# A change to a kernel

A Trainium2 kernel in Tile for eight cores. Each change is traced through the code before it is run; then its result is given, and at the end why.

## The inputs

From the reference program:

~~~python
kernel_name = 'mk_adaln_ffn_d1_seqx_r4_6548fc'
~~~

The reference program's inputs, by name, type and shape, before any split over the cores:

~~~text
x: bfloat16 [2, 1024, 256]
cond_512: bfloat16 [2, 128]
L0_cond_W_dec: bfloat16 [128, 7710]
L0_cond_b_dec: bfloat16 [7710]
L0_cond_V: bfloat16 [30, 256]
L0_ffn_gate_w: bfloat16 [8, 256]
L0_ffn_lb_bias: bfloat16 [8]
L0_ffn_w1: bfloat16 [8, 256, 256]
L0_ffn_w2: bfloat16 [8, 256, 256]
L0_ffn_cfc: bfloat16 [256, 256]
L0_ffn_cproj: bfloat16 [256, 256]
~~~

## The kernel

This version passes the check below.

~~~python
from concourse import bass, mybir
from concourse.kernels.custom_comms.operand import DstId, remote_transfer
from concourse.libnrt import PhysicalAddress, get_dma_mask_from_physical, logical_to_physical_core_id
F32 = mybir.dt.float32
BF = mybir.dt.bfloat16
ALU = mybir.AluOpType
ACTF = mybir.ActivationFunctionType
ENG = mybir.EngineType
N_CORES = 8
ALL = ("core_a", "core_b", "hbm")
def input_shard_spec():
    return {
        "x": ("core_a", ("core_b", "hbm"), None),
        "L0_ffn_w1": (ALL, None, None),
        "L0_ffn_w2": (ALL, None, None),
        "L0_ffn_cfc": (ALL, None),
        "L0_ffn_cproj": (ALL, None),
    }
def _phys(arm, rank):
    return logical_to_physical_core_id(arm.logical - arm.logical % N_CORES + rank, arm.node_id_4 & 1, trn_type="TRN2")
def _engines(arm, src, dst):
    return get_dma_mask_from_physical(_phys(arm, src), _phys(arm, dst))
def _routes(arm, ranks, per):
    me, taken, found = arm.pa.phys, 0, {}
    todo = [(bin(get_dma_mask_from_physical(me, _phys(arm, d))).count("1"), d) for d in ranks]
    for _, d in sorted(todo):
        ph = _phys(arm, d)
        free = get_dma_mask_from_physical(me, ph) & ~taken
        mask = sum(1 << e for e in [e for e in range(16) if free >> e & 1][:per])
        taken |= mask
        pa = PhysicalAddress.from_phys(ph)
        found[d] = (DstId(rid=pa.rid, pnc=pa.pnc), mask)
    return found
def kernel(tc, ins, outs):
    nc = tc.nc
    x, cond, W, bdec, V = ins["x"], ins["cond_512"], ins["L0_cond_W_dec"], ins["L0_cond_b_dec"], ins["L0_cond_V"]
    gw, lb, w1, w2 = ins["L0_ffn_gate_w"], ins["L0_ffn_lb_bias"], ins["L0_ffn_w1"], ins["L0_ffn_w2"]
    cfc, cproj = ins["L0_ffn_cfc"], ins["L0_ffn_cproj"]
    out = outs[0]
    with tc.sbuf_pool(name="sb", bufs=1) as sb, tc.psum_pool(name="ps", bufs=1) as ps:
        def T(shape, name, dt=BF):
            return sb.tile(shape, dt, name=name)
        def P(shape, name, tag, dt=F32):
            return ps.tile(shape, dt, name=name, tag=tag)
        mm, tp = nc.tensor.matmul, nc.tensor.transpose
        vcopy, acopy = nc.vector.tensor_copy, nc.scalar.copy
        Ud = T([128, 2, 32], "Ud", F32)
        Ad = T([128, 2, 256], "Ad")
        Ash = T([32, 256], "Ash")
        wd0 = T([128, 8, 256], "wd0")
        wd1 = T([128, 8, 256], "wd1")
        cpd = T([128, 8, 64], "cpd")
        og = T([128, 2, 8, 256], "og")
        Wt = T([128, 960], "Wt")
        muT = T([128, 2], "muT")
        mown = T([128, 1], "mown")
        V_ = T([30, 256], "V_")
        gwn = T([8, 256], "gwn")
        w1n = T([128, 2, 256], "w1n")
        w2n = T([128, 2, 256], "w2n")
        cpn = T([32, 256], "cpn")
        xn = T([128, 2, 256], "xn")
        cfn = T([32, 256], "cfn")
        Wl = T([128, 32], "Wl")
        bdl = T([128, 32], "bdl")
        bd = T([128, 2, 32], "bd")
        Ut = T([128, 2, 32], "Ut", F32)
        lb17 = T([128, 17], "lb17")
        one = T([128, 1], "one")
        ident = T([128, 128], "ident")
        dz = T([128, 512], "dz")
        Uf = T([128, 8, 32], "Uf", F32)
        Uh = T([128, 2, 32], "Uh")
        Ul = T([128, 2, 32], "Ul")
        e30 = T([128, 32], "e30")
        VT = T([128, 2, 40], "VT")
        sg = T([128, 2, 9], "sg", F32)
        pe = T([128, 2, 8], "pe", F32)
        rd = T([128, 2, 1], "rd", F32)
        with tc.manual_schedule(engines={ENG.SP, ENG.Activation, ENG.Pool, ENG.DVE}):
            nc.vector.memset(dz[:], 0.0)
            nc.vector.memset(ident[:], 0.0)
            nc.vector.memset(bd[:], 0.0)
            nc.vector.memset(Wl[:], 0.0)
            nc.vector.memset(bdl[:], 0.0)
            nc.vector.memset(bdl[0:1, 30:31], 1.0)
            nc.scalar.preload_act_table_set("natural_log_exp_and_others")
            for arm in tc.SwitchCoreId([ENG.SP]):
                r = arm.logical % N_CORES
                nc.sync.dma_start(out=Wt[:], in_=W[:, r * 960:(r + 1) * 960])
            nc.scalar.dma_start(out=muT[:], in_=cond.rearrange("b m -> m b"))
            nc.sync.dma_start(out=xn[:], in_=x[0].rearrange("(t p) d -> p t d", p=128))
            nc.scalar.dma_start(out=V_[:], in_=V[:, :])
            nc.sync.dma_start(out=w2n[:], in_=w2[0].rearrange("(t p) h -> p t h", p=128))
            nc.sync.dma_start(out=w1n[:], in_=w1[0].rearrange("(t p) d -> p t d", p=128))
            for arm in tc.SwitchCoreId([ENG.SP]):
                b = arm.logical % N_CORES // 4
                nc.sync.dma_start(out=mown[:], in_=cond[b:b + 1, :].rearrange("b m -> m b"))
            nc.sync.dma_start(out=cfn[:], in_=cfc[:, :])
            nc.vector.memset(lb17[:], 0.0)
            nc.vector.memset(lb17[0:1, 16:17], 1e30)
            nc.sync.dma_start(out=lb17[0:1, 8:16], in_=lb[:].unsqueeze(0))
            nc.gpsimd.dma_start(out=gwn[:], in_=gw[:, :])
            nc.gpsimd.affine_select(out=ident[:], in_=ident[:], pattern=[[-1, 128]], compare_op=ALU.not_equal, fill=1.0, base=0, channel_multiplier=1)
            nc.gpsimd.dma_start(out=bd[:, :, 0:30], in_=bdec[0:7680].rearrange("(p t k) -> p t k", p=128, t=2))
            nc.gpsimd.dma_start(out=Wl[:, 0:30], in_=W[:, 7680:7710])
            nc.gpsimd.dma_start(out=bdl[0:1, 0:30], in_=bdec[7680:7710].unsqueeze(0))
            nc.gpsimd.dma_start(out=cpn[:], in_=cproj[:, :])
            nc.vector.memset(Uf[:], 0.0)
            nc.vector.memset(e30[:], 0.0)
            nc.vector.memset(e30[0:1, 30:31], 1.0)
            nc.vector.memset(one[:], 1.0)
            nc.vector.memset(VT[:], 0.0)
            nc.vector.memset(sg[:], 1e-6)
        ob = T([128, 2, 256], "ob")
        w1T = T([128, 2, 256], "w1T")
        cfT = T([128, 2, 32], "cfT")
        cpT = T([128, 2, 32], "cpT")
        As = T([32, 256], "As")
        Ss = T([32, 32], "Ss")
        ws0 = T([128, 256], "ws0")
        ws1 = T([128, 256], "ws1")
        xT = T([128, 2, 256], "xT")
        GT = T([32, 17], "GT", F32)
        z = T([128, 256], "z", F32)
        zb = T([32, 256], "zb")
        top = T([128, 2, 8], "top", F32)
        wt = T([128, 2, 10], "wt", F32)
        lw = T([128, 2, 10], "lw", F32)
        cap = T([128, 2, 9], "cap", F32)
        dg = T([128, 2, 128], "dg")
        sx = T([128, 2, 8, 32], "sx")
        zs = T([128, 2, 256], "zs")
        rsh = T([128, 2, 256], "rsh")
        hsh = T([128, 2, 256], "hsh")
        mu32 = T([128, 2, 16], "mu32")
        with tc.manual_schedule(engines={ENG.PE, ENG.DVE, ENG.Activation, ENG.Pool}):
            serial = iter(range(99))
            def dummy(n, tag, cols=256):
                pd = P([128, 512], f"pd{next(serial)}", tag)
                for _ in range(n):
                    mm(pd[:, 0:cols], lhsT=dz[:, 0:128], rhs=dz[:, 0:cols], start=True, stop=True)
            def turned(dst, src, b):
                for a in range(2):
                    mm(dst[:, a * 128:(a + 1) * 128], lhsT=src[:, a, b], rhs=ident[:], start=True, stop=True)
            halves = slice(0, 128), slice(128, 256)
            dummy(12, "po1")
            vcopy(mu32[:], muT[:].unsqueeze(2).to_broadcast([128, 2, 16]))
            psU = [P([128, 120], f"psU{half}", ("m0", "m1")[half]) for half in range(2)]
            for half, copy in enumerate((vcopy, acopy)):
                for j in range(4):
                    mm(psU[half][32 * j:32 * j + 32], lhsT=mu32[:].rearrange("m b c -> m (b c)"), rhs=Wt[:, 240 * j + 120 * half:240 * j + 120 * half + 120], start=True, stop=True, tile_position=(0, 32 * j))
                copy(Uf[:, 4 * half:4 * half + 4, 0:30], psU[half][:].rearrange("p (i k) -> p i k", k=30))
            for t, copy in enumerate((vcopy, acopy)):
                px = P([128, 256], f"px{t}", ("h0", "h1")[t])
                for a in range(2):
                    mm(px[:, halves[a]], lhsT=xn[:, a, t::2], rhs=ident[:], start=True, stop=True)
                copy(xT[:, t], px[:])
            p20 = P([128, 256], "pw20", "h2")
            turned(p20, w2n, halves[0])
            acopy(ws0[:], p20[:])
            psV = P([128, 2, 40], "psV", "m0", BF)
            for t in range(2):
                tp(psV[:, t, 0:30], V_[:, halves[t]], ident[0:30, 0:30])
                tp(psV[:, t, 32:40], gwn[:, halves[t]], ident[0:8, 0:8])
            vcopy(VT[:, :, 0:30], psV[:, :, 0:30])
            vcopy(VT[:, :, 32:40], psV[:, :, 32:40])
            pw1 = [P([128, 256], f"pw1{b}", ("h3", "h0")[b]) for b in range(2)]
            for b in range(2):
                turned(pw1[b], w1n, halves[b])
                acopy(w1T[:, b], pw1[b][:])
            pcf = P([128, 2, 32], "pcf", "h1")
            for b in range(2):
                mm(pcf[:, b, :], lhsT=cfn[:, halves[b]], rhs=ident[0:32, 0:32], start=True, stop=True)
            with tc.collective(replica_groups=[list(range(8))], shared_outs=[Ud[:], Ad[:], Ash[:], wd0[:], wd1[:], cpd[:]], sems=6) as cc:
                i0 = cc.remote_dma_broadcast_einops(
                    Ud[:], Uf[0::4],
                    remote_sem=cc.sems[0], rearrange="R (j s) (p t) k -> s (R j p) t k", sizes={"t": 2, "j": 4})
                cc.wait_inc(cc.sems[0], i0, acquire=[Ud[:]])
                i2 = []
                i2.append(cc.remote_dma_broadcast_einops(wd0[:], ws0[:], remote_sem=cc.sems[1], local_sem=cc.sems[5], repeat="R p f -> S p R f"))
                nc.vector.tensor_tensor(out=Uh[:], in0=Ud[:], in1=bd[:], op=ALU.add)
                vcopy(cfT[:], pcf[:])
                nc.gpsimd.tensor_tensor(out=Ut[:], in0=Ud[:], in1=bd[:], op=ALU.add)
                nc.vector.tensor_tensor(out=Ul[:], in0=Ut[:], in1=Uh[:], op=ALU.subtract)
                psZ = [P([128, 128], f"psZ{n}", ("m1", "po0")[n]) for n in range(2)]
                def zpart(u, rhs, **how):
                    for n in range(2):
                        for j in range(4):
                            mm(psZ[n][32 * j:32 * j + 32], lhsT=u, rhs=rhs(n), start=how.get("start", False), stop=how.get("stop", False), tile_position=(0, 32 * j))
                for t in range(2):
                    zpart(Uh[:, t], lambda n: xT[:, t, halves[n]], start=(t == 0))
                zpart(Wl[:], lambda n: mown[:].to_broadcast([128, 128]))
                zpart(bdl[:], lambda n: one[:].to_broadcast([128, 128]))
                for t in range(2):
                    zpart(Ul[:, t], lambda n: xT[:, t, halves[n]], stop=(t == 1))
                vcopy(z[:, 0:128], psZ[0][:])
                psG = P([32, 17], "psG", "m0")
                mm(psG[:], lhsT=e30[:], rhs=lb17[:], start=True, stop=False, skip_group_check=True)
                for t in range(2):
                    mm(psG[:, 0:16], lhsT=VT[:, t, 0:32], rhs=VT[:, t, 32:40].unsqueeze(1).to_broadcast([128, 2, 8]), start=False, stop=(t == 1), skip_group_check=True)
                acopy(GT[:], psG[:])
                acopy(z[:, 128:256], psZ[1][:])
                psA = P([32, 256], "psA", "po1")
                for t in range(2):
                    mm(psA[:], lhsT=VT[:, t, 0:32], rhs=w1T[:, t, :], start=(t == 0), stop=(t == 1))
                acopy(As[:], psA[:])
                psS = P([32, 32], "psS", "h3")
                for t in range(2):
                    mm(psS[:], lhsT=VT[:, t, 0:32], rhs=cfT[:, t, :], start=(t == 0), stop=(t == 1))
                vcopy(Ss[:], psS[:])
                p21 = P([128, 256], "pw21", "h0")
                turned(p21, w2n, halves[1])
                vcopy(ws1[:], p21[:])
                psL = [P([128, 17], f"psL{t}", ("h1", "h2")[t]) for t in range(2)]
                for t in range(2):
                    mm(psL[t][:], lhsT=z[0:32, t * 128:(t + 1) * 128], rhs=GT[:], start=True, stop=True)
                    nc.scalar.activation(out=pe[:, t, 0:8], in_=psL[t][:, 0:8], func=ACTF.Exp, scale=-1.0)
                pcp = P([128, 2, 32], "pcp", "m1")
                for b in range(2):
                    mm(pcp[:, b, :], lhsT=cpn[:, halves[b]], rhs=ident[0:32, 0:32], start=True, stop=True)
                acopy(cpT[:], pcp[:])
                po0, po1 = P([128, 256], "po0", "po0"), [P([128, 160], "po10", "po1"), None]
                def residual(dst, cols, t):
                    mm(dst[:], lhsT=ident[:], rhs=xn[:, t, cols], start=True, stop=False, skip_group_check=True)
                residual(po0, slice(0, 256), 0)
                cuts = slice(0, 160), slice(160, 256)
                residual(po1[0], cuts[0], 1)
                def idle(n):
                    for _ in range(n):
                        mm(po1[0][:], lhsT=dz[:, 0:128], rhs=dz[:, 0:160], start=False, stop=False, skip_group_check=True)
                idle(6)
                for arm in tc.SwitchCoreId([ENG.Pool]):
                    r = arm.logical % N_CORES
                    cc.remote_dma_fused([
                        remote_transfer(dst_ids=[to], dma_engine_mask=mask, remote_sem=cc.sems[2].sem, src=As[:], dst=Ad[32 * (r % 4):32 * (r % 4) + 32, r // 4, :])
                        for to, mask in _routes(arm, range(N_CORES), 2).values()], local_sem=cc.sems[5])
                i3 = cc.remote_dma_broadcast_einops(Ash[:].rearrange("p (r f) -> p r f", r=8), Ss[:], remote_sem=cc.sems[3], local_sem=cc.sems[5], repeat="R p f -> S p R f")
                i2.append(cc.remote_dma_broadcast_einops(wd1[:], ws1[:], remote_sem=cc.sems[4], local_sem=cc.sems[5], repeat="R p f -> S p R f"))
                nc.gpsimd.tensor_copy(zb[:], z[0:32, :])
                i4 = cc.remote_dma_broadcast_einops(cpd[:], cpT[:].rearrange("p b c -> p (b c)"), remote_sem=cc.sems[4], repeat="R p f -> S p R f")
                cc.wait_inc(cc.sems[3], i3, acquire=[Ash[:]])
                cc.wait_inc(cc.sems[2], 16, acquire=[Ad[:]])
                psh = [P([128, 256], f"psh{h}", ("h0", "h3")[h]) for h in range(2)]
                for h in range(2):
                    mm(psh[h][:], lhsT=Ash[:, halves[h]], rhs=zb[:], start=True, stop=True)
                idle(6)
                vts, vstt, vrec = nc.vector.tensor_scalar, nc.vector.scalar_tensor_tensor, nc.vector.reciprocal
                chain = [
                    lambda t: nc.vector.max(out=top[:, t, :], in_=psL[t][:, 8:16]),
                    lambda t: vts(out=cap[:, t, :], in0=psL[t][:, 8:17], scalar1=top[:, t, 1:2], scalar2=1e-30, op0=ALU.is_ge, op1=ALU.max),
                    lambda t: vts(out=pe[:, t, 0:8], in0=pe[:, t, 0:8], scalar1=1e30, scalar2=1.0, op0=ALU.min, op1=ALU.add),
                    lambda t: vrec(out=sg[:, t, 0:8], in_=pe[:, t, 0:8]),
                    lambda t: vstt(out=wt[:, t, 0:9], in0=sg[:, t, :], scalar=1.0, in1=cap[:, t, :], op0=ALU.mult, op1=ALU.min, accum_out=wt[:, t, 9:10]),
                ]
                for i, t in ((2, 0), (0, 0), (3, 0), (1, 0), (2, 1), (0, 1), (4, 0), (3, 1), (1, 1), (4, 1)):
                    chain[i](t)
                experts = slice(0, 4), slice(4, 8)
                def root(t, g):
                    nc.scalar.activation(out=sx[:, t, experts[g], :], in_=lw[:, t, experts[g]].unsqueeze(2).to_broadcast([128, 4, 32]), func=ACTF.Exp, scale=0.5)
                def vrelu(u):
                    vts(out=u[0], in0=u[1][:], scalar1=0.0, scalar2=None, op0=ALU.max)
                def arelu(u):
                    nc.scalar.activation(out=u[0], in_=u[1][:], func=ACTF.Relu)
                def diagonal(t):
                    vts(out=dg[:, t, :], in0=ident[:], scalar1=rd[:, t, :], scalar2=None, op0=ALU.mult)
                for t in range(2):
                    nc.scalar.activation(out=lw[:, t, :], in_=wt[:, t, :], func=ACTF.Ln)
                    if t == 1:
                        arelu((rsh[:, 1], psh[1]))
                    nc.scalar.activation(out=rd[:, t, :], in_=lw[:, t, 9:10], func=ACTF.Exp, scale=-0.5)
                    for g in range(2):
                        root(t, g)
                    if t == 0:
                        diagonal(0)
                        vrelu((rsh[:, 0], psh[0]))
                cc.wait_inc(cc.sems[1], i2[0], acquire=[wd0[:]])
                cc.wait_inc(cc.sems[4], i2[1] + i4, acquire=[wd1[:], cpd[:]])
                cc.wait_inc(cc.sems[5], 64, acquire_for_writing=[ws0[:], As[:], Ss[:], ws1[:]])
            def weight(t, gs, tag):
                psB = P([128, len(gs), 128], f"psB{t}{gs[0]}", tag)
                for i, g in enumerate(gs):
                    mm(psB[:, i, :], lhsT=sx[:, t, experts[g], :].rearrange("p j k -> p (j k)"), rhs=dg[:, t, :], start=True, stop=True)
                return psB
            def scale(t, gs, psB):
                nc.vector.tensor_tensor(out=zs[:, gs[0]:gs[0] + len(gs), halves[t]], in0=psB[:], in1=z[:, halves[t]].unsqueeze(1).to_broadcast([128, len(gs), 128]), op=ALU.mult)
            rr, hd = T([128, 2, 4, 2, 2, 128], "rr"), T([128, 2, 4, 2, 2, 128], "hd")
            def layer1(t, gs, tags):
                ph = [P([128, len(gs), 2, 128], f"ph{t}{gs[0]}{j}", tags[j]) for j in range(4)]
                for i, g in enumerate(gs):
                    for h in range(2):
                        for j in range(4):
                            mm(ph[j][:, i, h, :], lhsT=Ad[32 * j:32 * j + 32, g, halves[h]], rhs=zs[32 * j:32 * j + 32, g, halves[t]], start=True, stop=True)
                return [(rr[:, t, j, gs[0]:gs[0] + len(gs)], ph[j], hd[:, t, j, gs[0]:gs[0] + len(gs)]) for j in range(4)]
            def square(u, eng=nc.vector):
                eng.tensor_tensor(out=u[2], in0=u[0], in1=u[0], op=ALU.mult)
            def layer2(dst, cols, t, g, j, last=False):
                for h in range(2):
                    mm(dst[:], lhsT=hd[:, t, j, g, h, :], rhs=(wd0, wd1)[h][:, 4 * g + j, cols], start=False, stop=(last and h == 1), skip_group_check=True)
            def shared2(dst, slots, t):
                for h in range(2):
                    mm(dst[:], lhsT=hsh[:, h, halves[t]], rhs=cpd[:, slots, 32 * h:32 * h + 32], start=False, stop=False, skip_group_check=True)
            whole = slice(0, 256)
            pB0, pB1 = weight(0, [0], "m0"), weight(0, [1], "m1")
            idle(5)
            scale(0, [0], pB0)
            scale(0, [1], pB1)
            diagonal(1)
            nc.vector.tensor_tensor(out=hsh[:], in0=rsh[:], in1=rsh[:], op=ALU.mult)
            ua = layer1(0, [0], ["h0", "h1", "h2", "h3"])
            pB2 = weight(1, [0, 1], "m0")
            scale(1, [0, 1], pB2)
            for j in range(4):
                arelu(ua[j])
                square(ua[j])
            shared2(po0, slice(0, 8), 0)
            ub = layer1(0, [1], ["m1", "h0", "h1", "m0"])
            for j in range(3):
                arelu(ub[j])
            square(ub[0])
            vrelu(ub[3])
            for j in (1, 2, 3):
                square(ub[j])
            for j in range(2):
                layer2(po0, whole, 0, 0, j)
            uc = layer1(1, [0, 1], ["h2", "h3", "m1", "h0"])
            arelu(uc[0])
            square(uc[0], nc.gpsimd)
            vrelu(uc[3])
            arelu(uc[1])
            arelu(uc[2])
            for j in (3, 1, 2):
                square(uc[j])
            for j in (2, 3):
                layer2(po0, whole, 0, 0, j)
            for j in range(4):
                layer2(po0, whole, 0, 1, j, j == 3)
            po1[1] = P([128, 96], "po11", "h1")
            residual(po1[1], cuts[1], 1)
            shared2(po1[0], slice(0, 5), 1)
            shared2(po1[1], slice(5, 8), 1)
            acopy(ob[:, 0, :], po0[:])
            for half in range(2):
                for j in (3, 1, 0, 2):
                    for g in range(2):
                        layer2(po1[half], cuts[half], 1, g, j, j == 2 and g == 1)
                acopy(ob[:, 1, cuts[half]], po1[half][:])
        sends = [(0, 0, 64, whole), (0, 64, 128, whole), (1, 0, 128, cuts[0]), (1, 0, 48, cuts[1]), (1, 48, 96, cuts[1]), (1, 96, 128, cuts[1])]
        with tc.collective(replica_groups=[list(range(8))], shared_outs=[og[:]], sems=len(sends)) as cc:
            for arm in tc.SwitchCoreId([ENG.Pool, ENG.SP]):
                r = arm.logical % N_CORES
                if r:
                    pa = PhysicalAddress.from_phys(_phys(arm, 0))
                    for i, (t, lo, hi, cols) in enumerate(sends):
                        cc.remote_dma(og[lo:hi, t, r, cols], ob[lo:hi, t, cols], remote_sem=cc.sems[i], pid=pa.pnc, routing_id=pa.rid, dma_engine_mask=_engines(arm, r, 0))
                else:
                    total = sum(bin(_engines(arm, s, 0)).count("1") for s in range(1, N_CORES))
                    to = out.rearrange("b (r t p) d -> t p (b r) d", r=4, p=128)
                    cc.wait_entry_barrier(synchronizes=[og[:]])
                    with tc.manual_schedule(engines={ENG.SP}):
                        for i, (t, lo, hi, cols) in enumerate(sends):
                            if i in (0, 2):
                                nc.sync.dma_start(out=to[t, :, 0, :], in_=ob[:, t, :])
                            cc.wait_inc(cc.sems[i], total, acquire=[og[lo:hi, t, :, cols]])
                            if cols != cuts[0]:
                                nc.sync.dma_start(out=to[t, lo:hi, 1:8, :], in_=og[lo:hi, t, 1:8])
~~~

## The check

Each version is built for the chip and then run in the instruction-level simulator with its race detector on. The run must end, and the outputs must be finite and agree with the reference within bounds. A version can fail by a data race, a semaphore race, a deadlock, NaN or inf, wrong values, a read of memory that it has not written, or a refusal by the build. The simulator fills memory that was never written with NaN and refuses most reads of bytes that still belong to an earlier tile. Tile gives a tile its slot at its first write; tiles of one tag take their slots in the order in which the code first writes them, while other ready work may be reordered; a deadlock over slots is found when the kernel is built. The race detector takes semaphore waits and drains, with what follows from them, as order. Queue order serves between TensorE's matmuls and transposes, except in the row-tile case below; on another engine it does not order a compute instruction's write after an earlier compute instruction's read, whatever the distance. It also counts as data races, when nothing orders them, two engines on one PSUM bank and 32-partition quadrant, reads included; two matmuls from different row tiles of one tiling mode into one bank and quadrant; and two Pool instructions in which different Q7 cores both read or both write the same 16 partitions, the cores being counted from each operand's start partition. A wait on an engine's compute instruction covers its earlier compute instructions. Most reads of SBUF or PSUM bytes last written under another tensor's name are refused, padding included.

## Change 1, to the kernel above

~~~diff
--- before.py
+++ after.py
@@ -131,7 +131,7 @@
         dg = T([128, 2, 128], "dg")
         sx = T([128, 2, 8, 32], "sx")
         zs = T([128, 2, 256], "zs")
-        rsh = T([128, 2, 256], "rsh")
+        rsh = T([128, 256], "rsh")
         hsh = T([128, 2, 256], "hsh")
         mu32 = T([128, 2, 16], "mu32")
         with tc.manual_schedule(engines={ENG.PE, ENG.DVE, ENG.Activation, ENG.Pool}):
@@ -258,22 +258,18 @@
                 experts = slice(0, 4), slice(4, 8)
                 def root(t, g):
                     nc.scalar.activation(out=sx[:, t, experts[g], :], in_=lw[:, t, experts[g]].unsqueeze(2).to_broadcast([128, 4, 32]), func=ACTF.Exp, scale=0.5)
-                def vrelu(u):
-                    vts(out=u[0], in0=u[1][:], scalar1=0.0, scalar2=None, op0=ALU.max)
-                def arelu(u):
-                    nc.scalar.activation(out=u[0], in_=u[1][:], func=ACTF.Relu)
                 def diagonal(t):
                     vts(out=dg[:, t, :], in0=ident[:], scalar1=rd[:, t, :], scalar2=None, op0=ALU.mult)
                 for t in range(2):
                     nc.scalar.activation(out=lw[:, t, :], in_=wt[:, t, :], func=ACTF.Ln)
                     if t == 1:
-                        arelu((rsh[:, 1], psh[1]))
+                        nc.scalar.activation(out=rsh[:], in_=psh[1][:], func=ACTF.Relu)
                     nc.scalar.activation(out=rd[:, t, :], in_=lw[:, t, 9:10], func=ACTF.Exp, scale=-0.5)
                     for g in range(2):
                         root(t, g)
                     if t == 0:
                         diagonal(0)
-                        vrelu((rsh[:, 0], psh[0]))
+                        vstt(out=hsh[:, 0], in0=psh[0][:], scalar=0.0, in1=psh[0][:], op0=ALU.max, op1=ALU.mult)
                 cc.wait_inc(cc.sems[1], i2[0], acquire=[wd0[:]])
                 cc.wait_inc(cc.sems[4], i2[1] + i4, acquire=[wd1[:], cpd[:]])
                 cc.wait_inc(cc.sems[5], 64, acquire_for_writing=[ws0[:], As[:], Ss[:], ws1[:]])
@@ -285,15 +281,18 @@
             def scale(t, gs, psB):
                 nc.vector.tensor_tensor(out=zs[:, gs[0]:gs[0] + len(gs), halves[t]], in0=psB[:], in1=z[:, halves[t]].unsqueeze(1).to_broadcast([128, len(gs), 128]), op=ALU.mult)
             rr, hd = T([128, 2, 4, 2, 2, 128], "rr"), T([128, 2, 4, 2, 2, 128], "hd")
-            def layer1(t, gs, tags):
-                ph = [P([128, len(gs), 2, 128], f"ph{t}{gs[0]}{j}", tags[j]) for j in range(4)]
-                for i, g in enumerate(gs):
-                    for h in range(2):
-                        for j in range(4):
-                            mm(ph[j][:, i, h, :], lhsT=Ad[32 * j:32 * j + 32, g, halves[h]], rhs=zs[32 * j:32 * j + 32, g, halves[t]], start=True, stop=True)
-                return [(rr[:, t, j, gs[0]:gs[0] + len(gs)], ph[j], hd[:, t, j, gs[0]:gs[0] + len(gs)]) for j in range(4)]
+            def layer1(t, g, ph):
+                for h in range(2):
+                    for j in range(4):
+                        mm(ph[j][:, g, h, :], lhsT=Ad[32 * j:32 * j + 32, g, halves[h]], rhs=zs[32 * j:32 * j + 32, g, halves[t]], start=True, stop=True)
+            def unit(t, ph, j, gs=slice(0, 2)):
+                return rr[:, t, j, gs], ph[j][:, gs], hd[:, t, j, gs]
+            def prelu(u):
+                nc.scalar.activation(out=u[0], in_=u[1], func=ACTF.Relu)
             def square(u, eng=nc.vector):
                 eng.tensor_tensor(out=u[2], in0=u[0], in1=u[0], op=ALU.mult)
+            def both(u):
+                vstt(out=u[2], in0=u[1], scalar=0.0, in1=u[1], op0=ALU.max, op1=ALU.mult)
             def layer2(dst, cols, t, g, j, last=False):
                 for h in range(2):
                     mm(dst[:], lhsT=hd[:, t, j, g, h, :], rhs=(wd0, wd1)[h][:, 4 * g + j, cols], start=False, stop=(last and h == 1), skip_group_check=True)
@@ -301,43 +300,46 @@
                 for h in range(2):
                     mm(dst[:], lhsT=hsh[:, h, halves[t]], rhs=cpd[:, slots, 32 * h:32 * h + 32], start=False, stop=False, skip_group_check=True)
             whole = slice(0, 256)
+            g0, g1 = slice(0, 1), slice(1, 2)
             pB0, pB1 = weight(0, [0], "m0"), weight(0, [1], "m1")
             idle(5)
             scale(0, [0], pB0)
             scale(0, [1], pB1)
             diagonal(1)
-            nc.vector.tensor_tensor(out=hsh[:], in0=rsh[:], in1=rsh[:], op=ALU.mult)
-            ua = layer1(0, [0], ["h0", "h1", "h2", "h3"])
+            nc.vector.tensor_tensor(out=hsh[:, 1], in0=rsh[:], in1=rsh[:], op=ALU.mult)
+            u0 = [P([128, 2, 2, 128], f"ph0{j}", f"h{j}") for j in range(4)]
+            layer1(0, 0, u0)
+            layer1(0, 1, u0)
             pB2 = weight(1, [0, 1], "m0")
             scale(1, [0, 1], pB2)
-            for j in range(4):
-                arelu(ua[j])
-                square(ua[j])
+            for g in (g0, g1):
+                prelu(unit(0, u0, 0, g))
+                square(unit(0, u0, 0, g))
+            for j in (1, 2):
+                prelu(unit(0, u0, j))
+            square(unit(0, u0, 1))
+            both(unit(0, u0, 3))
+            square(unit(0, u0, 2))
             shared2(po0, slice(0, 8), 0)
-            ub = layer1(0, [1], ["m1", "h0", "h1", "m0"])
+            shared2(po1[0], slice(0, 5), 1)
+            idle(1)
+            for j in (0, 1):
+                for g in range(2):
+                    layer2(po0, whole, 0, g, j)
+            u1 = [P([128, 2, 2, 128], f"ph1{j}", ("m1", "h0", "h1", "m0")[j]) for j in range(4)]
+            for g in range(2):
+                layer1(1, g, u1)
             for j in range(3):
-                arelu(ub[j])
-            square(ub[0])
-            vrelu(ub[3])
-            for j in (1, 2, 3):
-                square(ub[j])
-            for j in range(2):
-                layer2(po0, whole, 0, 0, j)
-            uc = layer1(1, [0, 1], ["h2", "h3", "m1", "h0"])
-            arelu(uc[0])
-            square(uc[0], nc.gpsimd)
-            vrelu(uc[3])
-            arelu(uc[1])
-            arelu(uc[2])
-            for j in (3, 1, 2):
-                square(uc[j])
-            for j in (2, 3):
-                layer2(po0, whole, 0, 0, j)
-            for j in range(4):
-                layer2(po0, whole, 0, 1, j, j == 3)
-            po1[1] = P([128, 96], "po11", "h1")
+                prelu(unit(1, u1, j))
+            square(unit(1, u1, 0), nc.gpsimd)
+            both(unit(1, u1, 3))
+            for j in (1, 2):
+                square(unit(1, u1, j))
+            for j in (3, 2):
+                for g in range(2):
+                    layer2(po0, whole, 0, g, j, j == 2 and g == 1)
+            po1[1] = P([128, 96], "po11", "h2")
             residual(po1[1], cuts[1], 1)
-            shared2(po1[0], slice(0, 5), 1)
             shared2(po1[1], slice(5, 8), 1)
             acopy(ob[:, 0, :], po0[:])
             for half in range(2):
~~~

### Trace

1. The diff, hunk by hunk.
 - `rsh` shrinks from [128, 2, 256] to [128, 256] (SBUF).
 - `vrelu` and `arelu` are removed. `psh[1]` still goes through ScalarE Relu into `rsh`. `psh[0]` now goes straight to `hsh[:, 0]` by `vstt(... in0=psh[0][:], scalar=0.0, in1=psh[0][:], op0=ALU.max, op1=ALU.mult)`.
 - `layer1` takes one `g` and ready-made tiles. `unit`, `prelu` and `both` are new, and `both` uses the same `vstt` form on `ph[j]`.
 - The main sequence changes: `u0` on tags h0 to h3, `u1` on m1, h0, h1, m0, `po11` on h2 in place of h1. The order of `shared2`, `idle` and `layer2` changes. No semaphore or collective line is altered.

2. Shapes and names. `rsh[:]` is [128, 256] and `psh[1][:]` is [128, 256]. `hsh[:, 0]` and `hsh[:, 1]` are [128, 256] each, so `hsh` is fully written under its own name before `shared2` reads it. `unit(0, u0, 3)` gives `rr[:, 0, 3, 0:2]`, `u0[3][:, 0:2]` and `hd[:, 0, 3, 0:2]`, all [128, 2, 2, 128]. With `g0` all three are [128, 1, 2, 128]. `vts`, `vstt` and `vrec` are bound in the same function, earlier. No remaining call names `vrelu` or `arelu`. SBUF shrinks.

3. PSUM size. Each `u0` or `u1` tile is 2·2·128·4 = 2048 bytes, exactly one bank. The tags are still m0, m1, h0 to h3, po0, po1: eight banks. One matmul writes 128 columns inside one bank.

4. Do the `start=True` matmuls into one bank destroy earlier results? In `u0[0]`, four groups write columns 0, 128, 256 and 384 onward, each one complete matmul. The Trainium skill's PSUM page says `first_mm` clears the bits over the bank and quadrants and leaves the data, so the columns survive.

5. Row tiles. `lhsT=Ad[32 * j:32 * j + 32, ...]` puts j = 0..3 in four row tiles, and each j writes its own `ph[j]`, its own bank. The first trip (h=0, j=0) writes h0, the next h1, the last h3. No two row tiles share a bank within `u0`. In `u1` they are m1, h0, h1, m0, again distinct. But h0 passes from `u0[0]` (row tile 0) to `u1[1]` (row tile 1): is that ordered? `u1[1]` takes the slot only after the readers of `u0[0]`, the two `prelu` calls, which themselves wait for the earlier matmuls. That closes the question.

6. Slots and deadlock. First writes run:
 - m0: `pB0`, `pB2`, `u1[3]`; m1: `pB1`, `u1[0]`.
 - h0: `psh0`, `u0[0]`, `u1[1]`; h1: `psL0`, `u0[1]`, `u1[2]`.
 - h2: `psL1`, `u0[2]`, `po11`; h3: `psh1`, `u0[3]`.

 TensorE needs `scale(0, [0], pB0)` before `pB2`, and `diagonal(1)` stands before it on VectorE as well. `layer2` for j = 0 and 1 needs the VectorE squares, which need only `u0` and ScalarE. `u1[3]` needs `scale(1, [0, 1], pB2)`, issued before those squares. `po11` needs `prelu(unit(0, u0, 2))`, issued before `u1`. Every edge points backward, so no cycle forms.

7. Same-bank access by two engines. `prelu(unit(0, u0, 0, g0))` reads h0 after both `layer1` calls have written it. Could TensorE still write h0 then? Tile tracks dependencies by bank, so the read follows the writes. For each j only one of ScalarE or VectorE reads the tile. No two engines are left unordered on one bank.

8. Accumulation. `po0` gets `residual`, `shared2`, then j = 0, 1 for both g, then j = 3, 2. The last has `stop` at j == 2 and g == 1. Every (g, j) pair occurs once: eight pairs times two h. `po1[0]` receives one `shared2` (moved earlier) and one `idle(1)`, which adds zeros from `dz`. `po11` is first written by `residual` with `start=True` in its own bank.

9. Pool. `square(unit(1, u1, 0), nc.gpsimd)` reads `rr` and writes `hd`, both SBUF. The rule against GpSimd touching PSUM is respected. Its cores work on their own partitions in every operand.

10. Operands of the new VectorE form. `vstt` takes `in0` and `in1` as tensors, and both are `psh[0][:]`, a PSUM tile; in `both(u)`, `in0=u[1], in1=u[1]` are slices of `u0[3]` and then `u1[3]`, PSUM again. Before the change, VectorE read PSUM through `vts` with one tensor input, and squares read `rr` or `rsh` from SBUF; `scale` has one PSUM and one SBUF input. Is two legal? The Trainium skill's page on PSUM states that a VectorE instruction may take at most one tensor input from PSUM, and that given two, the second reads as zeros with no error. Being the same address is not among the exceptions it names (pointer scalars and the match pairs).

11. Following the value: `max(psh, 0) * 0 = 0`, so `hsh[:, 0]` is 0 throughout, and `hd[:, 0, 3]` and `hd[:, 1, 3]` are 0 too. `shared2` loses its h = 0 half. `layer2` loses j = 3 for g = 0 and 1, thus experts 3 and 7 of eight, for every token and both t. The outputs stay finite because `residual` and the other terms remain. Such a loss is far above bf16 rounding.

12. Weighing. Slots, banks, row tiles, accumulation order and names hold up. The three `vstt` instructions with two PSUM tensors break the operand rule on every schedule. The stated effect is silent zeros, so a finite mismatch is the forecast. A refusal of the operand pair at build is the next likeliest, though no printed line shows such a check.

Verdict before the run: it gives wrong values (chance of passing: 14 in 100).

### Result

The version was refused by the build.

~~~text
AssertionError: scalar_tensor_tensor: in0 and in1 cannot both be in PSUM; an instruction reads at most one non-scalar input from PSUM (copy one to SBUF first)
~~~

## Trying a fix

Step 10 found it: the refused scalar_tensor_tensor is `vstt`, whose in0 and in1 are both `psh[0][:]`, or both `u[1]` in `both`, called for `u0` and `u1`. The build asserts the rule. Both printed forms need their second product operand in SBUF.

~~~diff
--- before.py
+++ after.py
@@ -270,5 +270,6 @@
                     if t == 0:
                         diagonal(0)
-                        vstt(out=hsh[:, 0], in0=psh[0][:], scalar=0.0, in1=psh[0][:], op0=ALU.max, op1=ALU.mult)
+                        vts(out=hsh[:, 0], in0=psh[0][:], scalar1=0.0, scalar2=None, op0=ALU.max)
+                        nc.vector.tensor_tensor(out=hsh[:, 0], in0=hsh[:, 0], in1=hsh[:, 0], op=ALU.mult)
                 cc.wait_inc(cc.sems[1], i2[0], acquire=[wd0[:]])
                 cc.wait_inc(cc.sems[4], i2[1] + i4, acquire=[wd1[:], cpd[:]])
@@ -293,5 +294,6 @@
                 eng.tensor_tensor(out=u[2], in0=u[0], in1=u[0], op=ALU.mult)
             def both(u):
-                vstt(out=u[2], in0=u[1], scalar=0.0, in1=u[1], op0=ALU.max, op1=ALU.mult)
+                vts(out=u[0], in0=u[1], scalar1=0.0, scalar2=None, op0=ALU.max)
+                square(u)
             def layer2(dst, cols, t, g, j, last=False):
                 for h in range(2):
~~~

Each `vts` reads one PSUM tensor and writes SBUF; the square then reads SBUF only. `rsh` stays small, because `hsh[:, 0]` is squared in place, and the `rr` slices for j = 3 are otherwise unused. No tile, tag or semaphore count changes. The remaining risk is a fault in the new PSUM tile order that the refusal hid, though steps 5 to 8 found none, so a pass is likely. Chance of passing: 88 in 100.

The patched version passed the check.

The pass bears out that the `vstt` form with two PSUM tensors, of which the code makes three instructions, was the fault, and it shows that the check finds no second one in the new PSUM order. The message reports one assertion and does not say which of the three raised it; the patched version was not run on a chip. The patch cures the fault and adds no order beyond what the split needs. It gives up the fusion of relu and square in one VectorE instruction, in `hsh[:, 0]` and in tile 3 of `u0` and `u1`. Neither hunk was tested alone.

## Why change 1 failed

The deciding rule is in the message, and the Trainium skill's page on PSUM gives the same limit; naming one address twice is no exception. The builder refuses the pair, so no value is ever computed. Before the change, `vrelu` read PSUM through `vts` with a single tensor input, and every square took both of its inputs from `rr` or `rsh` in SBUF.

The trace in hindsight. Step 10 found the right lines and the right rule. The wrong turn is in step 11, which follows values as if the program were built, and in step 12: "The stated effect is silent zeros, so a finite mismatch is the forecast". That took the behaviour of an instruction that runs and assumed that one would be built. The check's own text lists "a refusal by the build" among the failures. Both operands are visibly PSUM tiles when the instruction is made, so a builder check could meet them before any value exists. Step 12 put refusal second because no printed line shows such a check; the operand assertion was indeed not printed before the run, so the ranking was a judgement and not a reading.

Step 11's account of zeroed `hsh[:, 0]` and `hd` was never run, since the failing version was not built. The patched version keeps the tiles, tags and TensorE order of change 1 and passes, which bears out the conclusions of steps 5, 6 and 8 for that version.

To carry over. When a change makes a VectorE instruction with two tensor inputs, check whether both lie in PSUM, the same tile included; a pointer scalar does not count. If both do, and the instruction is not one of the match pairs that the page excepts, the operand rule is broken. For `scalar_tensor_tensor` the message shows that the builder refuses it, so forecast the refusal ahead of wrong values.
